# Regrouping of the sixteen token blocks into the two expert phases, with block offsets taken from list positions

A Trainium2 kernel in Tile, reviewed for correctness before it was run.

## The reference

~~~python
import numpy as np
import jax
import jax.numpy as jnp
def _softmax(x, axis=-1):
    return jax.nn.softmax(x, axis=axis)
def _gelu(x):
    return jax.nn.gelu(x, approximate=True)
def _silu(x):
    return jax.nn.silu(x)
def _sigmoid(x):
    return jax.nn.sigmoid(x)
def _layernorm(x, axis=-1, eps=1e-05):
    m = jnp.mean(x, axis=axis, keepdims=True)
    v = jnp.var(x, axis=axis, keepdims=True)
    return (x - m) / jnp.sqrt(v + eps)
def _scatter_add(tgt, idx, src, axis=0):
    return tgt.at[idx].add(src)
def _segment_sum(src, seg, n):
    return jax.ops.segment_sum(src, seg, n)
kernel_name = 'mk_adaln_d1_jaxref_r4_254cea'
def setup_inputs(seed: int=0):
    np.random.seed(seed)
    _w = jnp.asarray
    def _L0_attn_setup():
        import jax, jax.numpy as jnp
        import numpy as np
        D = 256
        H = 16
        HD = D // H
        B = 2
        T = 512
        def _apply_rotary(x, rope):
            x1, x2 = (x[..., ::2], x[..., 1::2])
            sin, cos = (rope[..., ::2], rope[..., 1::2])
            return jnp.concatenate([x1 * cos - x2 * sin, x1 * sin + x2 * cos], axis=-1)
        key = jax.random.key(seed)
        k0, k1, k2 = jax.random.split(key, 3)
        s = 1.0 / np.sqrt(D)
        return {'x': jax.random.normal(k0, (B, T, D), dtype=jnp.float32), 'qkv_w': jax.random.normal(k1, (D, 3 * D), dtype=jnp.float32) * s, 'qkv_b': jnp.zeros((3 * D,), dtype=jnp.float32), 'out_w': jax.random.normal(k2, (D, D), dtype=jnp.float32) * s, 'out_b': jnp.zeros((D,), dtype=jnp.float32)}
    _L0_attn_in = _L0_attn_setup()
    def _L0_ffn_setup():
        import jax, jax.numpy as jnp
        import numpy as np
        B, S, H = (1, 512, 256)
        E = 16
        I = 192
        TOPK = 4
        G = 4
        TOPK_G = 2
        SCALE = 2.5
        N_SHARED = 1
        def _route(x, gate_w, gate_bias):
            n = x.shape[0]
            logits = jnp.einsum('nh,eh->ne', x.astype(jnp.float32), gate_w)
            scores = jax.nn.sigmoid(logits)
            sb = scores + gate_bias
            gs = sb.reshape(n, G, E // G)
            group_scores = jnp.sum(jax.lax.top_k(gs, 2)[0], axis=-1)
            _, gidx = jax.lax.top_k(group_scores, TOPK_G)
            gmask = jnp.sum(jax.nn.one_hot(gidx, G, dtype=sb.dtype), axis=1)
            emask = jnp.repeat(gmask, E // G, axis=-1)
            masked = jnp.where(emask > 0, sb, -jnp.inf)
            _, tidx = jax.lax.top_k(masked, TOPK)
            w = jnp.take_along_axis(scores, tidx, axis=1)
            w = w / (jnp.sum(w, axis=-1, keepdims=True) + 1e-20)
            return (tidx, w * SCALE)
        key = jax.random.key(seed)
        ks = jax.random.split(key, 9)
        def rn(k, shape, scale=0.02):
            return jax.random.normal(k, shape, dtype=jnp.float32) * scale
        return dict(hidden_states=jax.random.normal(ks[0], (B, S, H), dtype=jnp.float32), gate_w=rn(ks[1], (E, H)), gate_bias=jax.random.normal(ks[2], (E,), dtype=jnp.float32) * 0.1, w1=rn(ks[3], (E, I, H)), w2=rn(ks[4], (E, H, I)), w3=rn(ks[5], (E, I, H)), ws1=rn(ks[6], (I * N_SHARED, H)), ws2=rn(ks[7], (H, I * N_SHARED)), ws3=rn(ks[8], (I * N_SHARED, H)))
    _L0_ffn_in = _L0_ffn_setup()
    _L0_c = _w((lambda *s: np.random.randn(*s).astype(np.float32) * 0.05)(4, 256))
    _L0_wmod = _w((lambda *s: np.random.randn(*s).astype(np.float32) * 0.05)(256, 6 * 256) * 256 ** (-0.5))
    _d = {'L0_attn_x': _L0_attn_in['x'], 'L0_attn_qkv_w': _L0_attn_in['qkv_w'], 'L0_attn_qkv_b': _L0_attn_in['qkv_b'], 'L0_attn_out_w': _L0_attn_in['out_w'], 'L0_attn_out_b': _L0_attn_in['out_b'], 'L0_ffn_gate_w': _L0_ffn_in['gate_w'], 'L0_ffn_gate_bias': _L0_ffn_in['gate_bias'], 'L0_ffn_w1': _L0_ffn_in['w1'], 'L0_ffn_w2': _L0_ffn_in['w2'], 'L0_ffn_w3': _L0_ffn_in['w3'], 'L0_ffn_ws1': _L0_ffn_in['ws1'], 'L0_ffn_ws2': _L0_ffn_in['ws2'], 'L0_ffn_ws3': _L0_ffn_in['ws3'], 'L0_c': _L0_c, 'L0_wmod': _L0_wmod}
    _x0 = _d['L0_attn_x']
    _d['L0_attn_x'] = jax.random.normal(jax.random.fold_in(jax.random.key(seed), 1), (4, 2048, 256), dtype=_x0.dtype)
    del _x0
    return _d
def reference(L0_attn_x, L0_attn_qkv_w, L0_attn_qkv_b, L0_attn_out_w, L0_attn_out_b, L0_ffn_gate_w, L0_ffn_gate_bias, L0_ffn_w1, L0_ffn_w2, L0_ffn_w3, L0_ffn_ws1, L0_ffn_ws2, L0_ffn_ws3, L0_c, L0_wmod):
    def _L0_attn_ref(x, qkv_w, qkv_b, out_w, out_b):
        import jax, jax.numpy as jnp
        import numpy as np
        D = 256
        H = 16
        HD = D // H
        B = 2
        T = 512
        def _apply_rotary(x, rope):
            x1, x2 = (x[..., ::2], x[..., 1::2])
            sin, cos = (rope[..., ::2], rope[..., 1::2])
            return jnp.concatenate([x1 * cos - x2 * sin, x1 * sin + x2 * cos], axis=-1)
        Bx, Tx, Dm = x.shape
        qkv = (x @ qkv_w + qkv_b).reshape(Bx, Tx, 3, H, HD).transpose(2, 0, 3, 1, 4)
        q, k, v = (qkv[0], qkv[1], qkv[2])
        inv_freq = 1.0 / 10000.0 ** (jnp.arange(0, HD, 2, dtype=jnp.float32) / HD)
        t = jnp.arange(Tx, dtype=jnp.float32)
        freqs = t[:, None] * inv_freq[None, :]
        rope = jnp.concatenate([jnp.sin(freqs), jnp.cos(freqs)], axis=-1)
        q = _apply_rotary(q, rope)
        k = _apply_rotary(k, rope)
        scale = HD ** (-0.5)
        scores = jnp.einsum('bhqd,bhkd->bhqk', q, k) * scale
        causal_mask = jnp.triu(jnp.ones((Tx, Tx), dtype=bool), 1)
        scores = jnp.where(causal_mask, -jnp.inf, scores)
        attn = jax.nn.softmax(scores, axis=-1)
        out = jnp.einsum('bhqk,bhkd->bhqd', attn, v)
        out = out.transpose(0, 2, 1, 3).reshape(Bx, Tx, Dm)
        return out @ out_w + out_b
    def _L0_ffn_ref(hidden_states, gate_w, gate_bias, w1, w2, w3, ws1, ws2, ws3):
        import jax, jax.numpy as jnp
        import numpy as np
        B, S, H = (1, 512, 256)
        E = 16
        I = 192
        TOPK = 4
        G = 4
        TOPK_G = 2
        SCALE = 2.5
        N_SHARED = 1
        def _route(x, gate_w, gate_bias):
            n = x.shape[0]
            logits = jnp.einsum('nh,eh->ne', x.astype(jnp.float32), gate_w)
            scores = jax.nn.sigmoid(logits)
            sb = scores + gate_bias
            gs = sb.reshape(n, G, E // G)
            group_scores = jnp.sum(jax.lax.top_k(gs, 2)[0], axis=-1)
            _, gidx = jax.lax.top_k(group_scores, TOPK_G)
            gmask = jnp.sum(jax.nn.one_hot(gidx, G, dtype=sb.dtype), axis=1)
            emask = jnp.repeat(gmask, E // G, axis=-1)
            masked = jnp.where(emask > 0, sb, -jnp.inf)
            _, tidx = jax.lax.top_k(masked, TOPK)
            w = jnp.take_along_axis(scores, tidx, axis=1)
            w = w / (jnp.sum(w, axis=-1, keepdims=True) + 1e-20)
            return (tidx, w * SCALE)
        b, s, h = hidden_states.shape
        x = hidden_states.reshape(-1, h)
        tidx, tw = _route(x, gate_w, gate_bias)
        n = x.shape[0]
        combine = jnp.zeros((n, E), x.dtype).at[jnp.arange(n)[:, None], tidx].add(tw)
        g = jnp.einsum('nh,eih->nei', x, w1)
        u = jnp.einsum('nh,eih->nei', x, w3)
        hact = jax.nn.silu(g) * u * combine[:, :, None]
        y = jnp.einsum('nei,ehi->nh', hact, w2)
        shared = jnp.einsum('ni,hi->nh', jax.nn.silu(x @ ws1.T) * (x @ ws3.T), ws2)
        return (y + shared).reshape(b, s, h)
    x = L0_attn_x
    mod = (_silu(L0_c) @ L0_wmod).reshape(L0_c.shape[0], 6, 1, -1)
    sa, ca, ga, sb, cb, gb = (mod[:, 0], mod[:, 1], mod[:, 2], mod[:, 3], mod[:, 4], mod[:, 5])
    ga = (2 * (ga >= 0) - 1) * jnp.maximum(jnp.abs(ga), 0.25)
    gb = (2 * (gb >= 0) - 1) * jnp.maximum(jnp.abs(gb), 0.25)
    h = _layernorm(x, axis=-1) * (1 + ca) + sa
    x = x + ga * _L0_attn_ref(h, L0_attn_qkv_w, L0_attn_qkv_b, L0_attn_out_w, L0_attn_out_b)
    h = _layernorm(x, axis=-1) * (1 + cb) + sb
    x = x + gb * _L0_ffn_ref(h, L0_ffn_gate_w, L0_ffn_gate_bias, L0_ffn_w1, L0_ffn_w2, L0_ffn_w3, L0_ffn_ws1, L0_ffn_ws2, L0_ffn_ws3)
    return x
_drawn_inputs = setup_inputs
def setup_inputs(seed=0):
    import zlib
    import numpy as np
    out = dict(_drawn_inputs(seed))
    spreads = {'L0_attn_qkv_b': (0.0, 0.306), 'L0_attn_out_b': (0.0, 0.34)}
    factors = {'L0_ffn_gate_w': 8.0,
     'L0_ffn_gate_bias': 8.0,
     'L0_ffn_w1': 8.0,
     'L0_ffn_w2': 8.0,
     'L0_ffn_w3': 8.0,
     'L0_ffn_ws1': 8.0,
     'L0_ffn_ws2': 8.0,
     'L0_ffn_ws3': 8.0}
    for name, (base, spread) in spreads.items():
        noise = np.random.default_rng([zlib.crc32(name.encode()), seed]).standard_normal(out[name].shape)
        drawn = base * np.exp(spread * noise) if base else spread * noise
        out[name] = jnp.asarray(drawn.astype(out[name].dtype))
    for name, factor in factors.items():
        out[name] = (out[name] * factor).astype(out[name].dtype)
    return out
~~~

## The kernel before

This version passed the check below.

Parts that the change does not touch are left out, as marked.

~~~python
from contextlib import ExitStack
import concourse.bass as bass
import concourse.tile as tile
from concourse import mybir
from concourse.masks import make_causal_mask, make_identity
from concourse._compat import with_exitstack
F32 = mybir.dt.float32
FR = mybir.dt.float32r
BF = mybir.dt.bfloat16
U32 = mybir.dt.uint32
I32 = mybir.dt.int32
AF = mybir.ActivationFunctionType
ALU = mybir.AluOpType
AX = mybir.AxisListType
P = 128
B, T, D = 4, 2048, 256
H, HD = 16, 16
NG = 4
BT = 512
HB = BT // 2
NQ = T // BT
NB = B * NQ
E, I = 16, 192
EW = 2 * 2 * I + 2 * D
N = B * T
TT = 256
TC = TT // P
PHASES = (range(NB - NQ), range(NB - NQ, NB))
ROW = D + 4 + 4 + 8
VG = 4 * (HD + 1) + 16
SCALE = HD**-0.5
EPS = 1e-5
NEG = -1e30
class Budget:
    def __init__(self):
        self.bank, self.vector, self.pool = 1, 0.0, 0.0
    def step(self, vector, pool):
        self.bank = 1
        self.vector = min(self.vector + vector, 2.0)
        self.pool = min(self.pool + pool, 2.5)
    def has(self, need):
        bank, vector, pool = need
        return bank <= self.bank and (not vector or self.vector > 0) and (not pool or self.pool > 0)
    def take(self, need):
        bank, vector, pool = need
        self.bank -= bank
        self.vector -= vector
        self.pool -= pool
class Background:
    def __init__(self, budget):
        self.queue = []
        self.budget = budget
        self.need = (0, 0, 0)
        self.pulled = 0
    def add(self, gen):
# ... lines 56 to 58 left out
    def ready(self):
        if self.queue:
            self.need = next(self.queue[0])
    def pull(self, n=1):
        while n > 0 and self.queue:
            self.budget.take(self.need)
# ... lines 65 to 71 left out
    def fill(self, n=99):
        while n > 0 and self.queue and self.budget.has(self.need):
            self.pull(1)
            n -= 1
    def drain(self):
        while self.queue:
            self.pull(1)
class Phase:
    def __init__(self, blocks):
        self.blocks = blocks
        self.tokens = len(blocks) * BT
        self.region = self.tokens + TT
        self.pairs = -(-((4 * self.tokens + E * (TT - 1)) // TT) // 2)
# ... lines 85 to 103 left out
):
    nc = tc.nc
    PSUM = bass.MemoryType.PSUM
    EN = mybir.EngineType
    const = ctx.enter_context(tc.tile_pool(name="const", bufs=1))
    dram = ctx.enter_context(tc.tile_pool(name="dram", bufs=1, space=bass.MemoryType.DRAM))
    ident = const.tile([P, P], F32, name="ident")
    make_identity(nc, ident)
    mhalf = const.tile([P, 4], F32, name="mhalf")
    nc.vector.memset(mhalf, -0.5)
    cT = const.tile([P, 2, B], F32, name="cT")
    nc.sync.dma_start(cT, c)
    gwT = const.tile([P, 2, E], F32, name="gwT")
    gbias = const.tile([P, E], F32, name="gbias")
    bef = const.tile([P, E, E], F32, name="bef")
    sml = const.tile([P, 2 + len(PHASES), E], F32, name="sml")
    befb = const.tile([P, E, E], BF, name="befb")
    iota, steps = (sml[:, k, :] for k in range(2))
    iota_p = const.tile([P, 1], F32, name="iota_p")
    nc.gpsimd.iota(iota_p, [[0, 1]], base=0, channel_multiplier=1, allow_small_or_imprecise_dtypes=True)
    earlier = const.tile([P, P], BF, name="earlier")
# ... lines 125 to 129 left out
    ones = const.tile([P, P], BF, name="ones")
    nc.vector.memset(ones, 1.0)
    phases = [Phase(blocks) for blocks in PHASES]
    phase_of = {n: ph for ph in phases for n in ph.blocks}
    for k, ph in enumerate(phases):
        ph.xs = dram.tile([E * ph.region, ROW], F32, name=f"xs{k}")
        ph.yd = dram.tile([4 * ph.tokens + 2 * ph.pairs * TT, D], F32, name=f"yd{k}")
        ph.first = sml[:, 2 + k, :]
        ph.run = const.tile([P, E], F32, name=f"run{k}")
        ph.name = str(k)
    aside = const.tile([P, 2, TC], F32, name="aside")
# ... lines 141 to 144 left out
    four = const.tile([P, 4], F32, name="four")
# ... lines 146 to 148 left out
    zeros = const.tile([P, ROW], F32, name="zeros")
    mod = const.tile([P, 4, B], F32, name="mod")
    rowd = dram.tile([B, 4 * D], F32, name="rowd")
    def later_constants():
# ... lines 153 to 156 left out
        nc.vector.tensor_copy(befb, bef)
        for ph in phases:
            nc.vector.tensor_copy(ph.run, ph.first)
    x1d = [dram.tile([P, 4 * D], F32, name=f"x1d{n}") for n in range(NB)]
    hTd = [dram.tile([P, 2 * BT], F32, name=f"hTd{n}") for n in range(NB)]
    rowx = const.tile([P, NB, 4, 4], U32, name="rowx")
    between = const.tile([1, 1], F32, name="between")
# ... lines 164 to 169 left out
    def normalise(xb, pools, xn, apart=1):
        mv = pools.tile([P, 4, 2], F32, tag="mv", name="mv")
        for t in range(4):
            yield 0, 0.6, 0
            st = pools.tile([P, 6], F32, tag="bst", name="bst")
# ... lines 175 to 177 left out
        rs = pools.tile([P, 4], F32, tag="rs", name="rs")
# ... lines 179 to 189 left out
    def transposed(rows, to, pools, psum, tag, evict):
        hT = pools.tile([P, 2, BT], F32, tag=to, name=to, bufs=1)
        for k in range(2):
            if k:
                yield 1, 0, 0
            pt = psum.tile([P, BT], F32, tag=tag, name="pt")
# ... lines 196 to 201 left out
    def route(lg, tp, apart):
        sc = tp.tile([P, 4, E], F32, tag="sc", name="sc")
# ... lines 204 to 207 left out
        sb = tp.tile([P, 4, E], F32, tag="sb", name="sb")
# ... lines 209 to 211 left out
        prs = tp.tile([P, 16, 6], F32, tag="prs", name="prs", bufs=1)
# ... lines 213 to 215 left out
        gs = tp.tile([P, 4, 4], F32, tag="gs", name="gs")
        nc.vector.tensor_reduce(gs.rearrange("p t g -> p (t g)"), prs, AX.X, ALU.max)
        yield 0, 0.8, 0
        def ranks(v, k, allowed):
# ... lines 220 to 223 left out
            gt = tp.tile(full, BF, tag=f"gt{k}", name=f"gt{k}", bufs=1)
# ... lines 225 to 227 left out
            eq = tp.tile(full, BF, tag=f"eq{k}", name=f"eq{k}", bufs=1)
            nc.vector.tensor_tensor(eq, other, own, ALU.is_equal)
            with_ = befb[:, :k, :k].unsqueeze(1).to_broadcast(full)
            todo = [(eq, eq, with_, ALU.mult), (gt, gt, eq, ALU.add)]
            if allowed is not None:
                todo.append((gt, gt, allowed.unsqueeze(2).to_broadcast(full), ALU.mult))
            for out, in0, in1, op in todo:
# ... lines 235 to 241 left out
            rk = tp.tile([P, 4, k], F32, tag=f"rk{k}", name=f"rk{k}")
# ... lines 243 to 245 left out
        am = tp.tile([P, 4, E], BF, tag="am", name="am")
# ... lines 247 to 256 left out
        ch = tp.tile([P, 4, E], F32, tag="ch", name="ch")
        nc.vector.scalar_tensor_tensor(ch, re, 4.0, am, ALU.is_lt, ALU.mult)
        w = tp.tile([P, 4, E], F32, tag="w", name="w")
        nc.vector.tensor_mul(w, ch, sc)
        den = tp.tile([P, 4], F32, tag="den", name="den")
# ... lines 262 to 269 left out
    def send(n, xp, tp, psum, tag, apart=1):
# ... lines 271 to 275 left out
        row = xp.tile([P, 4, ROW], F32, tag="xs", name="row")
        xb = row[:, :, :D]
        nc.sync.dma_start(xb, x1d[n].rearrange("p (t d) -> p t d", d=D))
        if modbs[1] != n // NQ:
            modbs[1] = n // NQ
            modb = tp.tile([P, 2, D], F32, tag="modb", name="modb", bufs=1)
            nc.sync.dma_start(
                modb.rearrange("p m d -> p (m d)"), rowd[n // NQ, D : 3 * D].partition_broadcast(P)
            )
            modbs[0] = modb
# ... lines 286 to 302 left out
        lg = psum.tile([P, 4, E], F32, tag=tag, name="lg")
# ... lines 304 to 314 left out
        chb = tp.tile([P, 4, E], BF, tag="chb", name="chb")
# ... lines 316 to 318 left out
        pk = psum.tile([P, 5, E], F32, tag=tag, name="pk")
# ... lines 320 to 324 left out
        for t in range(1, 5):
            for at, width in (((t, 5 - t),) if t < 4 else ((4, 1),)):
                nc.tensor.matmul(
                    to[:, at * E : (at + width) * E],
                    lhsT=ones,
                    rhs=flat[:, : width * E],
# ... lines 331 to 334 left out
        pos = tp.tile([P, 4, E], F32, tag="pos", name="pos")
# ... lines 336 to 338 left out
        full = [P, 4, 4, E]
        sel = tp.tile(full, F32, tag="sel", name="sel", bufs=1)
        nc.vector.tensor_tensor(
            sel,
            re.unsqueeze(2).to_broadcast(full),
            iota[:, :4].unsqueeze(1).unsqueeze(3).to_broadcast(full),
            ALU.is_equal,
        )
        nc.vector.tensor_mul(sel, sel, ch.unsqueeze(2).to_broadcast(full))
        iotas = iota.unsqueeze(1).unsqueeze(2).to_broadcast(full)
        for of, to in (
            (pos.unsqueeze(2).to_broadcast(full), None),
            (w.unsqueeze(2).to_broadcast(full), row[:, :, D + 4 : D + 8]),
            (iotas, row[:, :, D : D + 4]),
        ):
            yield 0, 1.0, 0
            each = tp.tile(full, F32, tag="each", name="each", bufs=1)
            nc.vector.tensor_mul(each, sel, of)
            if to is None:
                got = tp.tile([P, 4, 4], F32, tag="got", name="got", bufs=1)
                nc.vector.tensor_reduce(got, each, AX.X, ALU.add)
                nc.vector.tensor_copy(rowx[:, n], got)
            else:
                nc.vector.tensor_reduce(to, each, AX.X, ALU.add)
        nc.vector.tensor_scalar_add(
            row[:, :, D + 8 :],
            four.unsqueeze(2).to_broadcast([P, 4, 8]),
            4.0 * (n - ph.blocks[0]) * BT,
        )
        yield 0, 0, 0
        for t in range(4):
            for j in range(4):
                yield 0, 0, 1.1
                s_ = nc.gpsimd.indirect_dma_start(
                    out=ph.xs[:, :],
                    out_offset=bass.IndirectOffsetOnAxis(ap=rowx[:, n, t, j : j + 1], axis=0),
                    in_=row[:, t, :],
                    in_offset=None,
                )
                group = "rows" + ph.name
                tc.declare_no_dep(s_.ins, group=group, reason="rows are distinct")
                tc.add_to_no_dep_group(group, s_.ins)
                nc.gpsimd.memset(between, 0.0)
    tabs = ctx.enter_context(tc.tile_pool(name="tabs", bufs=1))
    beyond = tabs.tile([P, 1], F32, name="beyond")
    beyondi = tabs.tile([P, 1], I32, name="beyondi")
    def find_tiles(ph):
        pairs = ph.pairs
        def small_tile(name, shape):
            return tabs.tile(shape, F32, tag=name, name=name)
        yield 0, 0.8, 0
        nrow = small_tile("nrow", [P, E])
        nc.vector.tensor_sub(nrow, ph.run, ph.first)
        more = small_tile("more", [P, E, E])
        ntile = small_tile("ntile", [P, E])
# ... lines 394 to 419 left out
        for c_ in range(2):
            nc.vector.tensor_scalar(which[:, c_ : c_ + 1], iota_p, 2.0, float(c_), ALU.mult, ALU.add)
        at = small_tile("at", [P, 2])
        nc.vector.tensor_scalar(at, which, last, None, ALU.min)
        past = small_tile("past", both)
        nc.vector.tensor_tensor(
            past,
            upto.unsqueeze(1).to_broadcast(both),
            at.unsqueeze(2).to_broadcast(both),
            ALU.is_le,
        )
# ... lines 431 to 442 left out
        nc.vector.tensor_reduce(back, mine, AX.X, ALU.add)
        nc.vector.scalar_tensor_tensor(tab[:, :, 1], at, float(TT), back, ALU.mult, ALU.subtract)
        yield 0, 1.0, 0
        real = small_tile("real", [P, 2])
# ... lines 447 to 450 left out
        nc.vector.tensor_scalar(many, last, float(1 - 2 * ph.usual), 0.0, ALU.add, ALU.max)
        if ph is phases[0]:
            nc.vector.tensor_copy(beyond, many)
        else:
            nc.vector.tensor_max(beyond, beyond, many)
        nc.vector.tensor_copy(beyondi, beyond)
        tabi = tabs.tile([P, 2, 3], I32, tag="tabi", name="tabi")
        nc.vector.tensor_copy(tabi, tab)
        tabd = dram.tile([pairs, 6], I32, name="tabd" + ph.name)
        nc.sync.dma_start(tabd, tabi[:pairs].rearrange("p c k -> p (c k)"))
        ph.table = tabs.tile([P, pairs, 2, 3], I32, name="table" + ph.name)
# ... lines 462 to 468 left out
        ph.whose = tabs.tile([P, pairs, 2], F32, name="whose" + ph.name)
        nc.vector.tensor_copy(ph.whose, ph.table[:, :, :, 2])
    qd = [dram.tile([2 * NG * P, BT], F32, name=f"qd{n}") for n in range(NB)]
    kd = [dram.tile([2 * NG * P, BT], F32, name=f"kd{n}") for n in range(NB)]
    vd = [dram.tile([P, NG, 4, VG], F32, name=f"vd{n}") for n in range(NB)]
    with ExitStack() as actx:
        acst = actx.enter_context(tc.tile_pool(name="acst", bufs=1))
        kvp = actx.enter_context(tc.tile_pool(name="kv", bufs=3))
        xp = actx.enter_context(tc.tile_pool(name="xa", bufs=1))
        tp = actx.enter_context(tc.tile_pool(name="ta", bufs=2))
        ep = actx.enter_context(tc.tile_pool(name="ea", bufs=4))
        psp = actx.enter_context(tc.tile_pool(name="ps", bufs=3, space=PSUM))
        pop = actx.enter_context(tc.tile_pool(name="po", bufs=1, space=PSUM))
        wps = actx.enter_context(tc.tile_pool(name="wps", bufs=1, space=PSUM))
        actx.enter_context(tc.manual_schedule(engines={EN.PE, EN.Activation, EN.DVE, EN.Pool}))
        idb = acst.tile([P, P], BF, name="idb")
        nc.vector.tensor_copy(idb, ident)
        mask = acst.tile([P, 4, P], BF, name="mask")
# ... lines 487 to 489 left out
        pick = acst.tile([P, P], BF, name="pick")
# ... lines 491 to 494 left out
        for n in range(2):
            t_ = acst.tile([P, 4, 4, 2 + NQ], F32, name=f"mparts{n}")
            nc.gpsimd.memset(t_, NEG)
            mparts.append(t_)
            t_ = acst.tile([P, 4, P], BF, name=f"mb{n}")
            nc.gpsimd.memset(t_, 0.0)
            mbs.append(t_)
        wqkv = acst.tile([P, 2, 3 * D], F32, name="wqkv")
        bqkv = acst.tile([P, 3 * D], F32, name="bqkv")
        rp = acst.tile([P, T // P, 2, 2, HD // 2], F32, name="rp")
        wo = acst.tile([P, 2, D], F32, name="wo")
        ob = acst.tile([P, D], F32, name="ob")
# ... lines 507 to 512 left out
        va_new, vh = values(acst.tile([P, NG, 4, VG], F32, name="va"))
# ... lines 514 to 520 left out
        FIRST = 2
        def opening():
            full = [P, 2 * H, 2, HD // 2]
            xbs = [xp.tile([P, 4, D], F32, tag=tag, name="xb") for tag in ("xp", "xf")]
            wm = kvp.tile([P, 2, 6 * D], F32, tag="kt", name="wm")
# ... lines 526 to 538 left out
            sg = acst.tile([P, 2, B], F32, name="sg")
            nc.scalar.activation(sg, cT, AF.Sigmoid)
            nc.vector.tensor_mul(sg, sg, cT)
            def modulation():
                pm = wps.tile([P, 4, B], F32, tag="w", name="pm")
# ... lines 544 to 554 left out
            def gate(g):
                sign = tp.tile([B, D], F32, tag="garow", name="sign", bufs=1)
                nc.vector.tensor_scalar(sign, g, 0.0, 2.0, ALU.is_ge, ALU.mult)
                nc.vector.tensor_scalar_add(sign, sign, -1.0)
                mag = tp.tile([B, D], F32, tag="obg", name="mag", bufs=1)
# ... lines 560 to 563 left out
            def modulation_rows():
                rows = xp.tile([B, 4, D], F32, tag="xs", name="rows")
                for m in range(2):
                    pr = wps.tile([B, 2, D], F32, tag="w", name="pr")
# ... lines 568 to 589 left out
            def project(i):
                n, t = divmod(i, 4)
                if t == 0:
                    if n % 3:
                        t_ = kvp.tile([P, T // P, VG], F32, tag="vg", name="v0")
# ... lines 595 to 597 left out
                ps = psp.tile([P, 2, BT], F32, tag="s", name="first")
# ... lines 599 to 607 left out
                qk = ep.tile([P, 2, BT], F32, tag="e", name="qk0")
# ... lines 609 to 617 left out
            def rotate(i):
# ... lines 619 to 622 left out
                for s, eng in enumerate((nc.gpsimd, nc.vector)):
                    r_ = tp.tile(full, F32, tag=f"r{s}", name=f"r{s}", bufs=1)
# ... lines 625 to 634 left out
            def split(i):
                n, t = divmod(i, 4)
                xr = rots.pop(i)
                if t == 0:
                    t_ = kvp.tile([P, 2, T], FR, tag="kt", name="hl")
                    hls[n] = t_.rearrange("p k (c t) -> p k c t", t=BT)
                pt = wps.tile([P, 4, P], F32, tag="w", name="ptq")
# ... lines 642 to 650 left out
                whole = tp.tile([P, 4, P], F32, tag="whole", name="whole", bufs=1)
# ... lines 652 to 655 left out
                if n == 0 and t % 2:
                    at = slice((t - 1) * P, (t + 1) * P)
                    store(n, at, high[:, :, at], low[:, :, at], (nc.sync, nc.sync))
                elif t == 3:
                    store(n, slice(0, BT), high, low, (nc.sync, nc.sync))
# ... lines 661 to 680 left out
        def prologue(n):
            b, qb = divmod(n, NQ)
            yield 0, 0, 0
            xb = xp.tile([P, 4, D], F32, tag="xp", name="xb")
# ... lines 685 to 697 left out
            hT = yield from transposed(xn, "hT", tp, wps, "w", evict)
            rest = None
            parts_ = [None]
            def high_low(t, pt):
                if t % 2 == 0:
                    parts_[0] = tuple(
                        tp.tile([P, 4, HB], FR, tag=name, name=name, bufs=1)
# ... lines 705 to 708 left out
                whole = tp.tile([P, 4, P], F32, tag="whole", name="whole", bufs=1)
# ... lines 710 to 715 left out
            def halved(half, high, low):
                store(n, slice(half * HB, (half + 1) * HB), high, low, (nc.sync, nc.sync))
            for t in range(4):
                lT = [hT[:, k, t * P : (t + 1) * P] for k in range(2)]
                yield 1, 0.7, 0
                pq = wps.tile([P, BT], F32, tag="w", name="pq")
# ... lines 722 to 725 left out
                qk = tp.tile([P, 2 * D], F32, tag="qk", name="qk", bufs=1)
                nc.vector.tensor_add(qk, pq, bqkv[:, : 2 * D])
                yield 0, 0, 1.3 if rest is not None else 0
                if rest is not None:
                    lower(*rest)
                    if t == 2:
                        halved(0, *rest[2:])
                yield 1, 0.4, 0
                pv = wps.tile([P, D], F32, tag="w", name="pv")
# ... lines 735 to 746 left out
                for s in range(2):
                    yield 0, 0, 1.3
                    r_ = tp.tile(full, F32, tag=f"r{s}", name=f"r{s}", bufs=1)
# ... lines 750 to 761 left out
                pt = wps.tile([P, 4, P], F32, tag="w", name="ptq")
# ... lines 763 to 769 left out
                high, low = parts_[0]
                rest = (cols, whole, high, low)
            yield 0, 0, 1.3
            lower(*rest)
            yield 0, 0, 0
            halved(1, *rest[2:])
            nc.sync.dma_start(vd[n], va_new)
        PIECES = 48
        qts, kts, vas = {}, {}, {}
        units = [[(n, g)] for n in range(NQ) for g in range(NG)]
        for n in range(NQ, NB, NQ):
            for pair in ((1, 2), (0, 3)):
                units += [[(n + k, g) for k in pair] for g in range(NG)]
        def pairs(rows, g):
            return rows[2 * g * P : (2 * g + 2) * P, :].rearrange("(q p) t -> p q t", p=P)
        def load(u):
            qt = kvp.tile([P, 2, 2, BT], FR, tag="qt", name="qt")
            for k, (n, g) in enumerate(units[u]):
                nc.sync.dma_start(qt[:, k].bitcast(F32), pairs(qd[n], g))
                qts[n, g] = qt[:, k]
            b, qb = divmod(n, NQ)
            kt = kvp.tile([P, 2, T], FR, tag="kt", name="kt")
            va = kvp.tile([P, T // P, VG], F32, tag="vg", name="vg")
            for kb in range(qb + 1):
                m = b * NQ + kb
                nc.sync.dma_start(
                    kt[:, :, kb * BT : (kb + 1) * BT].bitcast(F32), pairs(kd[m], g)
# ... lines 797 to 801 left out
        def row_max(n, g):
            qb = n % NQ
            qt, kt = qts[n, g], kts[n, g]
            turn_ = len(turns) % 2
            turns.append((n, g))
            parts = mparts[turn_]
            for q in range(2):
# ... lines 809 to 822 left out
                for kb in range(qb):
                    for t in range(4):
                        yield 0, 1.15, 0
                        ps = psp.tile([P, 2, BT], F32, tag="s", name="ps")
# ... lines 827 to 829 left out
                ps = psp.tile([P, 2, BT], F32, tag="s", name="ps")
# ... lines 831 to 847 left out
                for t in range(1, 4):
                    yield 0, 0.15 + 0.27 * t, 0
                    ps = psp.tile([P, 2, BT], F32, tag="s", name="ps")
# ... lines 851 to 853 left out
            negm = tp.tile([P, 2, 2, 4], F32, tag="negm", name="negm")
# ... lines 855 to 867 left out
        def max_rows(n, g, mb):
            yield 0, 0, 0
            yield 1, 0, 0
            pm = wps.tile([P, 2, BT], BF, tag="w", name="pmx")
            for t in range(4):
                nc.tensor.transpose(pm[:, 0, t * P : (t + 1) * P], mb[:, t, :], idb)
            mt = tp.tile([P, BT], BF, tag="mt", name="mt", bufs=3)
            nc.scalar.copy(mt, pm[:, 0, :])
            mts[n, g] = mt
        def max_pieces(unit):
            return sum(8 * (n % NQ + 1) + 1 for n, g in unit)
        atoks = {}
        def divided(n, g, osb):
            yield 0, 0, 0
            yield 1, 0.7, 0
            if g == 0:
                while len(atoks) > 1:
                    ends.pull(1)
                atoks[n] = tp.tile([P, 4, D], F32, tag="atok", name="atok")
            pt = wps.tile([P, 4, P], F32, tag="w", name="pot")
# ... lines 888 to 890 left out
            rl = tp.tile([P, 4, 4], F32, tag="rl", name="rl")
# ... lines 892 to 901 left out
        def finish(n):
            b = n // NQ
            yield 0, 0, 0
            if gates.get("batch") != b:
                gates["batch"] = b
                garow = tp.tile([P, D], F32, tag="garow", name="garow", bufs=1)
                nc.sync.dma_start(garow, rowd[b, :D].partition_broadcast(P))
                wog = tp.tile([P, 2, D], F32, tag="wog", name="wog", bufs=1)
# ... lines 910 to 912 left out
                obg = tp.tile([P, D], F32, tag="obg", name="obg", bufs=1)
# ... lines 914 to 916 left out
            xb = xp.tile([P, 4, D], F32, tag="xf", name="xb")
# ... lines 918 to 929 left out
            for t2 in range(2):
                yield 1, 0.7, 0
                ps = wps.tile([P, 2, D], F32, tag="w", name="pj")
                for t in range(2):
                    at = (2 * t2 + t) * P
                    for k in range(2):
                        nc.tensor.matmul(
                            ps[:, t, :],
                            lhsT=aT[:, k, at : at + P],
                            rhs=wog[:, k, :],
                            start=(k == 0),
# ... lines 941 to 943 left out
            nc.sync.dma_start(x1d[n], xb.rearrange("p t d -> p (t d)"))
            if phase_of[n] is phases[0]:
                after.add(send(n, xp, tp, wps, "w"))
                finished.append(n)
                if len(finished) == len(phases[0].blocks):
                    after.add(find_tiles(phases[0]))
        budget = Budget()
        ahead, maxes, after_max, over, ends, after = (Background(budget) for _ in range(6))
# ... lines 952 to 963 left out
        def heads():
            for ph in phases:
                for e in range(E):
                    yield 0, 0, 0
# ... lines 968 to 976 left out
        after.add(heads())
        for n in range(FIRST, NQ):
            ahead.add(prologue(n))
        for n in range(NQ, NB, NQ):
            for k in (1, 2, 0, 3):
                ahead.add(prologue(n + k))
        need, starts = [], [0]
        order = [n for n in range(FIRST, NQ)]
        order += [n + k for n in range(NQ, NB, NQ) for k in (1, 2, 0, 3)]
        for u, unit in enumerate(units):
            b, qb = divmod(unit[-1][0], NQ)
            blocks = [b * NQ + k for k in range(qb + 1)]
            need.append(max([order.index(n) + 1 for n in blocks if n in order] + [0]))
            starts.append(starts[-1] + sum(4 * (n % NQ + 1) for n, g in unit))
        marks = [(0, 0)]
        for u in range(len(units)):
            step = starts[u - 1] - (starts[u - 1] - starts[u - 2]) // 3 if u > 1 else 0
            if need[u] > marks[-1][1]:
                marks.append((step, need[u]))
        def due(at):
            for (a0, v0), (a1, v1) in zip(marks, marks[1:]):
                if at <= a1:
                    return int(-(-PIECES * (v0 + (v1 - v0) * (at - a0) / (a1 - a0)) // 1))
            return PIECES * marks[-1][1]
        def weigh(step):
            n, g, k_, nkt, off, es, va = step
            if k_ == 0:
                pos_[0] = pop.tile([P, BT], F32, tag="po", name="po")
# ... lines 1005 to 1013 left out
            if k_ == nkt - 1:
                over.drain()
                osb = tp.tile([P, BT], F32, tag="osb", name="osb", bufs=1)
                nc.scalar.copy(osb, po)
                over.add(divided(n, g, osb))
        pos_ = [None]
        at = 0
        held = None
        for u, unit in enumerate(units):
            steps_ = []
            for n, g in unit:
                first_ = 4 * (n % NQ)
                steps_ += [
                    (n, g, k_, first_ + 4, max(0, k_ - first_) * P) for k_ in range(first_ + 4)
# ... lines 1028 to 1035 left out
            def draw(upto):
                nonlocal drawn
                want = min(left, -(-left * upto // sum(share)))
                n = min(int(want - drawn), 1 if want - drawn < 3 else 2)
                maxes.pull(n)
                drawn += n
            for s_, (n, g, k_, nkt, off) in enumerate(steps_):
                if k_ == 0:
                    while (n, g) not in mts:
                        after_max.pull(1)
                    qt, kt, va, mt = (of.pop((n, g)) for of in (qts, kts, vas, mts))
                if s_ == len(steps_) - len(steps_) // 3 and u + 2 < len(units):
                    ahead.pull(need[u + 2] * PIECES - ahead.pulled)
                    load(u + 2)
                es = [ep.tile([P, 2, BT], F32, tag="e", name="e") for q in range(2)]
                sts = [psp.tile([P, 2, BT], F32, tag="s", name="st") for q in range(2)]
# ... lines 1052 to 1082 left out
                draw(sum(share[:s_]) + (share[s_] / 2 if s_ < len(share) else 0))
                if held is not None:
                    weigh(held)
                draw(sum(share[: s_ + 1]))
                held = (n, g, k_, nkt, off, es, va)
                at += 1
                part = (BT - off) / BT
                budget.step(1.6 + 2.2 * part, (1.6 if k_ < nkt - 4 else 0.8) + 2.2 * part)
                over.fill(1)
                after_max.fill(1)
                ends.fill(2)
                if due(at) > ahead.pulled + 8:
                    ahead.pull(due(at) - ahead.pulled - 8)
                ahead.fill(due(at) - ahead.pulled)
                after.fill(3)
            maxes.drain()
        weigh(held)
        for rest in (over, ends, after):
            rest.drain()
    wp = ctx.enter_context(tc.tile_pool(name="wexp", bufs=4))
    xp = ctx.enter_context(tc.tile_pool(name="xm", bufs=2))
    tp = ctx.enter_context(tc.tile_pool(name="tm", bufs=2))
    hp = ctx.enter_context(tc.tile_pool(name="hm", bufs=3))
    lp = ctx.enter_context(tc.tile_pool(name="late", bufs=1))
    banks = ctx.enter_context(tc.tile_pool(name="banks", bufs=8, space=PSUM))
    ctx.enter_context(tc.manual_schedule(engines={EN.PE, EN.Activation, EN.DVE, EN.Pool}))
    wsh = hp.tile([P, EW], F32, name="wsh", bufs=1)
    nc.sync.dma_start(wsh, w_all[E])
    gbs = hp.tile([P, B, D], F32, name="gbs", bufs=1)
    for b in range(B):
        nc.sync.dma_start(gbs[:, b, :], rowd[b, 3 * D :].partition_broadcast(P))
    def bank(name, shape=(P, 2 * TT)):
        return banks.tile(list(shape), F32, tag="b", name=name)
    pairs = [(ph, i) for ph in phases for i in range(ph.usual)]
    split, end = phases[0].usual, len(pairs)
    pairs += [(ph, i) for ph in phases for i in range(ph.usual, ph.pairs)]
    wts_, xts, xTs = {}, {}, {}
    issued = []
# ... lines 1121 to 1127 left out
    def load(m):
        ph, i = pairs[m]
        wt = wp.tile([P, 2, EW], F32, tag="wt", name="wt")
        xt = xp.tile([P, 2, TC, ROW], F32, tag="xt", name="xt", bufs=5)
# ... lines 1132 to 1141 left out
    def turn(m, other=lambda: None):
        xt = xts[m].rearrange("p c t r -> p (c t) r")
        xT = tp.tile([P, 2, 2 * TT], F32, tag="xT", name="xT")
# ... lines 1145 to 1173 left out
    def inner_a(wt, xT, other=lambda: None):
# ... lines 1175 to 1177 left out
        ha = hp.tile([P, 2 * TT], F32, tag="ha", name="ha")
        silu_mul(ha, g, u)
        return ha
    def inner_b(wt, xT):
        gu = gate_up(wt, xT, 2 * P)
        hb = hp.tile([P, TT], F32, tag="hb", name="hb")
# ... lines 1184 to 1212 left out
    def give(m, ha, hb):
# ... lines 1214 to 1216 left out
        here = tp.tile(full, F32, tag="here", name="here")
# ... lines 1218 to 1229 left out
        ):
            each = tp.tile(full, F32, tag=f"is{k}", name=f"is{k}")
            nc.vector.tensor_mul(each, here, of)
            got = tp.tile([P, 2, TC], F32, tag=f"of{k}", name=f"of{k}")
# ... lines 1234 to 1237 left out
        to = tp.tile([P, 2, TC], U32, tag="to", name="to")
        there = tp.tile([P, 2, TC], F32, tag="there", name="there")
# ... lines 1240 to 1246 left out
        yt = hp.tile([P, 2 * TC, D], F32, tag="yt", name="yt")
        pss = outer(wts_.pop(m), ha, hb)
        for t in range(2 * TC):
            ps = pss[t // 2][:, t % 2, :]
            if t < 2:
                nc.scalar.activation(yt[:, t, :], ps, AF.Copy, scale=w[:, t : t + 1])
            else:
                nc.vector.tensor_scalar(yt[:, t, :], ps, w[:, t : t + 1], None, ALU.mult)
        for t in range(2 * TC):
            s_ = nc.gpsimd.indirect_dma_start(
                out=ph.yd[:, :],
                out_offset=bass.IndirectOffsetOnAxis(ap=to[:, t : t + 1], axis=0),
                in_=yt[:, t, :],
                in_offset=None,
            )
            group = "results" + ph.name
            tc.declare_no_dep(s_.ins, group=group, reason="rows are distinct")
            tc.add_to_no_dep_group(group, s_.ins)
            nc.gpsimd.memset(between, 0.0)
    bases, results = {}, {}
    def fetch(n):
        hT = xp.tile([P, 2, BT], F32, tag="hTs", name="hTs")
        nc.sync.dma_start(hT.rearrange("p k t -> p (k t)"), hTd[n])
        base = xp.tile([P, 4, D], F32, tag="base", name="base", bufs=5)
        nc.sync.dma_start(base.rearrange("p t d -> p (t d)"), x1d[n])
        bases[n] = base
        return hT
    def collect(n):
        ph = phase_of[n]
        at = 4 * (n - ph.blocks[0]) * BT
        yg = xp.tile([P, 4, 4, D], F32, tag="yg", name="yg")
        nc.sync.dma_start(
            yg.rearrange("p t j d -> p t (j d)"),
            ph.yd[at : at + 4 * BT, :].rearrange("(t p j) d -> p t (j d)", p=P, j=4),
        )
        results[n] = yg
    def shared(n, hT):
        def up(cols):
            ps = bank("sgu")
            for k in range(2):
                nc.tensor.matmul(
                    ps,
                    lhsT=wsh[:, k * 2 * I + cols : k * 2 * I + cols + P],
                    rhs=hT[:, k, :],
                    start=(k == 0),
                    stop=(k == 1),
                )
            return ps
        yield 0, 0, 0
        g, u = up(0), up(P)
        ha = hp.tile([P, BT], F32, tag="sha", name="sha", bufs=1)
        nc.scalar.activation(ha, g, AF.Sigmoid)
        yield 0, 0, 0
        yield 0, 0, 0
        nc.vector.tensor_mul(ha, ha, g)
        nc.vector.tensor_mul(ha, ha, u)
        gu = up(2 * P)
        hb = hp.tile([P, HB], F32, tag="shb", name="shb", bufs=1)
        parts = []
        for half in range(2):
            rows = slice(64 * half, 64 * half + 64)
            cols = slice(half * HB, (half + 1) * HB)
            nc.scalar.activation(hb[rows, :], gu[:64, cols], AF.Sigmoid)
            parts.append((hb[rows, :], gu[:64, cols], gu[64:, cols]))
# ... lines 1311 to 1320 left out
        y = hp.tile([P, 4, D], F32, tag="sy", name="sy", bufs=1)
        for half in range(2):
            nc.vector.tensor_mul(
                y[:, 2 * half : 2 * half + 2],
                pss[half],
                gbs[:, n // NQ, :].unsqueeze(1).to_broadcast([P, 2, D]),
            )
        nc.gpsimd.tensor_tensor(bases[n], bases[n], y, ALU.add)
    def combine(n):
# ... lines 1330 to 1335 left out
        nc.vector.tensor_mul(
            yg[:, :, 0], yg[:, :, 0], gbs[:, n // NQ, :].unsqueeze(1).to_broadcast([P, 4, D])
        )
        nc.gpsimd.tensor_tensor(yg[:, :, 0], yg[:, :, 0], base, ALU.add)
# ... lines 1340 to 1342 left out
    def back():
        yield 0, 0, 0
        hT = fetch(0)
        collect(0)
        for n in range(NB):
            now, hT = hT, None
            if n + 1 < NB:
                yield 0, 0, 0
                hT = fetch(n + 1)
                if n + 1 in phases[0].blocks:
                    collect(n + 1)
            yield from shared(n, now)
            if n in phases[0].blocks:
                yield from combine(n)
    budget = Budget()
    late, rest = Background(budget), Background(budget)
    for n in phases[1].blocks:
        late.add(send(n, lp, lp, banks, "b", 3))
    late.add(find_tiles(phases[1]))
    for m in range(3):
        load(m)
    held = None
    turn(0)
    for m in range(end + 1):
        def other():
            if m < split:
                late.pull(1)
            else:
                rest.pull(2)
        if m == split + 1:
            rest.add(back())
        if m < end:
            ha = inner_a(wts_[m], xTs[m], other)
            other()
            if m + 1 < end:
                turn(m + 1, other)
        other()
        if held is not None:
            give(*held)
            other()
        if m < end:
            if m + 3 == split:
                late.drain()
            if m + 3 < end:
                load(m + 3)
            hb = inner_b(wts_[m], xTs.pop(m))
            held = (m, ha, hb)
        other()
        if m < split:
            other()
    rest.drain()
    more_tiles = nc.values_load(beyondi[0:1, 0:1], min_val=0, max_val=E)
    halves = [(n, half) for n in phases[1].blocks for half in range(2)]
    def collect_half(n, half):
        at = 4 * ((n - phases[1].blocks[0]) * BT + half * HB)
        yg = wp.tile([P, 2, 4, D], F32, tag="wt", name="yh")
        nc.sync.dma_start(
            yg.rearrange("p t j d -> p t (j d)"),
            phases[1].yd[at : at + 4 * HB, :].rearrange("(t p j) d -> p t (j d)", p=P, j=4),
        )
        return yg
    ygs = {k: collect_half(*k) for k in halves[:4]}
    for i, (n, half) in enumerate(halves):
        yg, y = ygs.pop((n, half)), bases[n][:, 2 * half : 2 * half + 2]
        nc.vector.tensor_add(yg[:, :, :2], yg[:, :, :2], yg[:, :, 2:])
        nc.vector.tensor_add(yg[:, :, 0], yg[:, :, 0], yg[:, :, 1])
        nc.vector.tensor_mul(
            yg[:, :, 0], yg[:, :, 0], gbs[:, n // NQ, :].unsqueeze(1).to_broadcast([P, 2, D])
        )
        nc.vector.tensor_add(y, y, yg[:, :, 0])
        at = n * BT + half * HB
        nc.scalar.dma_start(out[at : at + HB, :].rearrange("(t p) d -> p t d", p=P), y)
        if i + 4 < len(halves):
            ygs[halves[i + 4]] = collect_half(*halves[i + 4])
    with tc.If(more_tiles > 0):
        issued.clear()
        for m in range(end, len(pairs)):
            load(m)
            turn(m)
            ha = inner_a(wts_[m], xTs[m])
            hb = inner_b(wts_[m], xTs.pop(m))
            give(m, ha, hb)
        for n in range(NB):
            hT = fetch(n)
            collect(n)
# ... lines 1428 to 1440 left out
def kernel(**inputs):
# ... lines 1442 to 1457 left out
    n_ = np.arange(E, dtype=np.float32)
    small = np.stack([n_, n_ * TT, *(n_ * Phase(blocks).region + TT for blocks in PHASES)])
    arrays = {
        "x": v["attn_x"].reshape(B * T, D),
# ... lines 1462 to 1476 left out
    args = [
        nc.dram_tensor(k, a.shape, mybir.dt.from_np(a.dtype), kind="ExternalInput").ap()
        for k, a in arrays.items()
    ]
    args.append(nc.dram_tensor("out", (B * T, D), F32, kind="ExternalOutput").ap())
# ... lines 1482 to 1486 left out
~~~

## The change

The change enlarges the first expert phase from twelve blocks to fourteen, by adding blocks 13 and 14, which the last batch's attention finishes first. Only blocks 12 and 15 remain for the second phase, so more routing overlaps attention and fewer results remain for the tail. Phases are now lists, so row offsets use `ph.blocks.index(n)` in place of a difference from the first block. The background work of the shared expert and the combine is drawn four steps at a time, because the second phase has fewer tile pairs to hide it under.

~~~diff
--- before.py
+++ after.py
@@ -24,9 +24,9 @@
 EW = 2 * 2 * I + 2 * D
 N = B * T
 TT = 256
 TC = TT // P
-PHASES = (range(NB - NQ), range(NB - NQ, NB))
+PHASES = ([n for n in range(NB) if n not in (NB - NQ, NB - 1)], [NB - NQ, NB - 1])
 ROW = D + 4 + 4 + 8
 VG = 4 * (HD + 1) + 16
 SCALE = HD**-0.5
 EPS = 1e-5
@@ -362,9 +362,9 @@
                 nc.vector.tensor_reduce(to, each, AX.X, ALU.add)
         nc.vector.tensor_scalar_add(
             row[:, :, D + 8 :],
             four.unsqueeze(2).to_broadcast([P, 4, 8]),
-            4.0 * (n - ph.blocks[0]) * BT,
+            4.0 * ph.blocks.index(n) * BT,
         )
         yield 0, 0, 0
         for t in range(4):
             for j in range(4):
@@ -1272,9 +1272,9 @@
         bases[n] = base
         return hT
     def collect(n):
         ph = phase_of[n]
-        at = 4 * (n - ph.blocks[0]) * BT
+        at = 4 * ph.blocks.index(n) * BT
         yg = xp.tile([P, 4, 4, D], F32, tag="yg", name="yg")
         nc.sync.dma_start(
             yg.rearrange("p t j d -> p t (j d)"),
             ph.yd[at : at + 4 * BT, :].rearrange("(t p j) d -> p t (j d)", p=P, j=4),
@@ -1367,9 +1367,9 @@
         def other():
             if m < split:
                 late.pull(1)
             else:
-                rest.pull(2)
+                rest.pull(4)
         if m == split + 1:
             rest.add(back())
         if m < end:
             ha = inner_a(wts_[m], xTs[m], other)
@@ -1393,9 +1393,9 @@
     rest.drain()
     more_tiles = nc.values_load(beyondi[0:1, 0:1], min_val=0, max_val=E)
     halves = [(n, half) for n in phases[1].blocks for half in range(2)]
     def collect_half(n, half):
-        at = 4 * ((n - phases[1].blocks[0]) * BT + half * HB)
+        at = 4 * (phases[1].blocks.index(n) * BT + half * HB)
         yg = wp.tile([P, 2, 4, D], F32, tag="wt", name="yh")
         nc.sync.dma_start(
             yg.rearrange("p t j d -> p t (j d)"),
             phases[1].yd[at : at + 4 * HB, :].rearrange("(t p j) d -> p t (j d)", p=P, j=4),
~~~

## The check

The check is the build for the chip, then a run in the instruction-level simulator with its race detector on. The run must end, and the outputs must be finite and agree with the reference within bounds. The ways it can end:

A. it passes
B. a data race: two accesses to the same memory (SBUF, PSUM or DRAM) that nothing orders, a PSUM bank conflict among them
C. a semaphore race: a wait that different increments can meet, or an increment or clear that is not ordered with a wait and can change what the wait sees
D. deadlock or hang: instructions wait on each other for ever, whether the build finds the cycle, the simulator stops, or the run times out
E. NaN or inf turns up in an output or on the way
F. wrong values: finite, but they differ from the reference by more than the check allows
G. a read of memory that was never written or still holds another tile's data, or an access out of bounds
H. the build refuses the kernel: no space, an operand or instruction that the hardware rules do not allow, or a check of the builder such as low-precision accumulation
I. the chip stops the program with an error

## The review, before the run

**Sizes.**
- Phase 0 has 7168 tokens: (28672 + 4080) // 256 = 127 tiles, so 64 pairs. Phase 1 has 1024 tokens: 31 tiles, so 16 pairs.
- The old split gave 56 + 24, also 80 pairs, so the `table` and `whose` tiles take the same total space.
- 64 pairs fit the partitions of `tabi[:pairs]`.
- The largest `xs` row is about 16 × 7424 = 118784, exact in fp32.

**Offsets.** `send`, `collect` and `collect_half` all use `blocks.index(n)`. `xs`, `yd`, `first` and the host array `small` all derive from `Phase`, so writers and readers agree. `steps` holds only 16 multiples of 256. The old 6144-token phase already exceeded 4096, so the hidden tile count presumably covers more; it is a smaller doubt.

**Order of blocks.** The last batch runs (13, 14) and then (12, 15). `finished` reaches 14 after block 14, and `after.drain()` completes the sends and `find_tiles(phases[0])`. Phase 1's table is forced by `late.drain()` at `m + 3 == split`, before its first load.

**Tail.** `back()` skips `collect` and `combine` for 12 and 15 and does both for 13 and 14. `base` has five buffers and only two blocks stay resident. There are four halves in the four `wt` slots, and each output row is written by `combine` or by the half loop.

**`rest.pull(4)`.** From the visible yields, four steps allocate at most about five PSUM banks: `g`, `u`, `gu` and two outputs. With two held by the caller that is at most seven of eight. Longer pulls also shorten the time `g` and `u` stay open.

**Least trusted: `modb` in `send`.** The guard is `if modbs[1] != n // NQ:`. The tile comes from whichever pool the caller passes: `modb = tp.tile([P, 2, D], F32, tag="modb", name="modb", bufs=1)`.
- Before, attention sent blocks 0 to 11, leaving `modbs[1] == 2`. The late send of block 12 saw batch 3 and loaded a fresh tile from `lp`.
- Now attention also sends 13 and 14 through `after.add(send(n, xp, tp, wps, "w"))`. This sets `modbs[1] = 3`, with `modbs[0]` in pool `ta`.
- That pool closes with `actx`. Later `late.add(send(n, lp, lp, banks, "b", 3))` runs for 12 and 15. Since 12 // 4 = 15 // 4 = 3, no reload occurs and both sends use the tile of the closed pool.
- No visible line resets `modbs` between the stages, and the diff does not touch it.

**Consequence.** A tile's release depends on all its accessors, so `modb` now stays live until the late send of block 15. The pools `wexp`, `xm`, `tm`, `hm` and `late` need the space of the attention pools:
- `kv` alone is about 88 KiB per partition.
- `wexp` plus `xm` come to about 122 KiB per partition.
- The two sets cannot coexist in about 208 KiB, which is the usable SBUF per partition in the Trainium skill's SBUF page.

New tiles over `ta`'s space must wait for `modb`'s release. That release waits for vector work in the late sends, which needs `lp` tiles and follows `turn(0)` and `inner_a` in the manual engine order. This closes a cycle over slots, which the build should find.

If instead the pool's exit frees the bytes at once, the late sends read bytes owned by expert-stage tiles (G or B). The builder may also reject a tile of a closed pool outright (H). It passes only if a hidden line resets the cache.

The repair is to key the cache on the pool as well as the batch, or to clear `modbs` before the late sends.

A 0.13, B 0.08, C 0.01, D 0.36, E 0.02, F 0.05, G 0.18, H 0.16, I 0.01.

Forecast: D

## The result

The version deadlocked.

~~~text
DeadlockException: Deadlock detected!
Tile wt_26660 (needed by I-26671, InstDMACopy from kernel.py::1134) is waiting for a slot of tag 'wt' (without tag= or offset=, a tile's tag is its name) of pool 'wexp' (bufs=4); all of that tag's slots are held by wt_26348, wt_26390, wt_26432, wt_26516.
Tile hTs_34739 (needed by I-34740, InstDMACopy from kernel.py::1269) is waiting for a slot of tag 'hTs' (without tag= or offset=, a tile's tag is its name) of pool 'xm' (bufs=2); all of that tag's slots are held by hTs_34665, hTs_34671.
Tile base_35129 (needed by I-35130, InstDMACopy from kernel.py::1271) is waiting for a slot of tag 'base' (without tag= or offset=, a tile's tag is its name) of pool 'xm' (bufs=5); all of that tag's slots are held by base_34667, base_34673, base_34741, base_34902, base_35008.
If the tiles on a line above must be live at the same time, raise bufs= for their tag or give some of them another tag.
  line 1482, in kernel: with tile.TileContext(nc) as tc:
~~~

## The repair

A later version passed the same check. Against the failing version:

~~~diff
--- before.py
+++ after.py
@@ -76,19 +76,20 @@
     def drain(self):
         while self.queue:
             self.pull(1)
 class Phase:
     def __init__(self, blocks):
         self.blocks = blocks
         self.tokens = len(blocks) * BT
         self.region = self.tokens + TT
         self.pairs = -(-((4 * self.tokens + E * (TT - 1)) // TT) // 2)
-        self.usual = -(-(4 * self.tokens + E * TT // 2) // (2 * TT))
+        padding = TT // 2 if self.tokens > E * TT else 3 * TT // 4
+        self.usual = -(-(4 * self.tokens + E * padding) // (2 * TT))
 @with_exitstack
 def adaln_attention_moe(
     ctx: ExitStack,
     tc: tile.TileContext,
     x: bass.AP,
     qkv_w: bass.AP,
     qkv_b: bass.AP,
     out_w: bass.AP,
     out_b: bass.AP,
@@ -1350,18 +1351,19 @@
                 yield 0, 0, 0
                 hT = fetch(n + 1)
                 if n + 1 in phases[0].blocks:
                     collect(n + 1)
             yield from shared(n, now)
             if n in phases[0].blocks:
                 yield from combine(n)
     budget = Budget()
     late, rest = Background(budget), Background(budget)
+    modbs[1] = None
     for n in phases[1].blocks:
         late.add(send(n, lp, lp, banks, "b", 3))
     late.add(find_tiles(phases[1]))
     for m in range(3):
         load(m)
     held = None
     turn(0)
     for m in range(end + 1):
         def other():
~~~

## Which parts matter

Each of these was run through the same check:

- only the part of the repair at lines 85 to 85 (from `self.usual = -(-(4 * self.tokens + E * TT // 2) // (2 * TT))`) of the failing version: deadlocked, as before
- only the part of the repair at lines 1359 to 1359 (from `for n in phases[1].blocks:`) of the failing version: produced NaN or inf ("NonfiniteError: yd1_85 has 17408 nan elements, 6.640625%")

## Why

**The fault.** `send` caches the modulation rows of a batch under the guard `if modbs[1] != n // NQ:`. The key is the batch alone, while the tile comes from the caller's pool: `modb = tp.tile([P, 2, D], F32, tag="modb", name="modb", bufs=1)`.

Before the change, attention sent blocks 0 to 11 and left the key at 2. The late send of block 12 saw batch 3 and loaded a new tile from `lp`.

The new `PHASES` puts blocks 13 and 14 into the first phase. Attention sends them through `after.add(send(n, xp, tp, wps, "w"))`, which leaves the key at 3 and a tile of pool `ta` in `modbs[0]`. The late sends of 12 and 15 also have 12 // 4 = 15 // 4 = 3. They make no new tile and read one whose pool closed with `actx`.

**Holder and waiter.** The holder `modb` comes first in code, in attention. Its last reader is the late send of block 15, pulled piecewise by `late.pull(1)` among the expert pairs. The waiter, by inference, comes between: an expert-stage tile over the space of `ta`, whose first write must wait for `modb`'s release. PE, Activation, DVE and Pool keep code order, so the work behind that write cannot overtake it, and the last read of `modb` is behind it.

**The message.** It names neither `modb` nor that waiter. Its three lines are DMA loads, consequences of the stop; those in `fetch` are issued by `nc.sync`, which is not in the manual order (line 1134 itself is left out above).
- Line 1134 is in `load`. wt_26348, wt_26390 and wt_26432 are 42 apart, which fits the three opening calls, `for m in range(3):`. The tile waiting on this line is from a later `load`, after `give`, which would free the oldest slot. No `wt` had come free.
- Lines 1269 and 1271 are in `fetch`. `fetch(0)` and `collect(0)` create three tiles and three DMAs, six numbers, exactly the step from hTs_34665 to hTs_34671. So these are blocks 0 and 1 of `back()`, and hTs_34739 is block 2. The bases held are blocks 0 to 4, and block 5 waits. Their readers stand much later in the stopped engines.

More `bufs=`, as the tool suggests, would therefore not address the cause (not run).

**The repair.** `modbs[1] = None` before the late sends makes block 12 load `modb` from `lp`, and block 15 then shares it. This is a cure: the late sends no longer read the `modb` of the closed pool. With this line alone the deadlock is gone and the run reaches the simulator.

The `usual` line is not what cures the deadlock, since alone it deadlocked as before. It removes a second fault, which the same change brought out. Phase 1 of the split before had 20 usual pairs, 40 tiles, for up to 47, and passed. Phase 1 now has `usual` = (4096 + 2048) / 512 = 12 pairs, or 24 tiles, where up to 31 may be needed. `collect_half` reads `yd` before `with tc.If(more_tiles > 0):` runs the remaining pairs. That branch then calls `fetch(n)` and `collect(n)` for every block again, so it seems meant to redo the results (its last lines are left out), but the early read has by then met unwritten rows. The error fits one such read: 1024 × 256 = 262144 elements, of which 17408 = 68 rows are NaN.

The repair gives 14 pairs, or 28 tiles, and leaves phase 0 at 60 pairs. That suffices for the checked data but is still below 31, so other inputs could bring the early read back (not run). The `index(n)` offsets and `rest.pull(4)` stay in the passing version.

**Not settled.** The evidence does not show which tile lies over `modb`, or whether one slot or the whole of `ta` stays held. The line that reads `modbs[0]` is left out above.

## On a chip

For the deadlock there is nothing to run: the traceback ends at `with tile.TileContext(nc) as tc:`, so the build stops before a program exists. Nothing shown tells what a chip would do with the late sends reading a tile of a closed pool.

## The review in hindsight

The review was right in letter and cause. The step that decided it was following `modbs` across the two stages: "Since 12 // 4 = 15 // 4 = 3, no reload occurs and both sends use the tile of the closed pool." The run with only the reset confirms this, and the review named that reset as a repair.

Its account of space left one step open. "The two sets cannot coexist" shows that expert tiles must reuse attention space, not that one of them lies over `modb`; the run with only the reset shows that the deadlock did depend on `modb`.

What it missed is the second fault. Under "Sizes" the review computed the worst case, "31 tiles, so 16 pairs", but did not raise `usual`, whose formula stands on a line left out above and gives 12 pairs for phase 1. Under "Tail" it then took the half loop as safe because "each output row is written". It did not ask whether the `yd` rows that loop reads had been written. The order is visible: `ygs = {k: collect_half(*k) for k in halves[:4]}` stands before `with tc.If(more_tiles > 0):`, so a pair beyond `usual` comes too late for that read. That the checked data needs such a pair shows only in the run. With the deadlock cured alone, that is how the version fails.

## What to carry to other kernels

When a change moves work between stages with different pools, look for cached tiles whose key leaves out the pool, and ask whether the first use in the new stage still reloads. A tile kept past its pool can stop the whole next stage, and the deadlock message may list only loads waiting behind it. When the same change shrinks a group, recompute every "usual" count against the worst case, and check what reads the results before the overflow path has run.
